# A change to a kernel

A Trainium2 kernel in raw Bass. Each change is traced through the code before it is run; then its result is given, and at the end why.

## The inputs

From the reference program:

~~~python
kernel_name = 'mk_decoder_preln_d1_seqx_r8_ec0aa5'
~~~

The reference program's inputs, by name, type and shape:

~~~text
x: float32 [2, 256, 256]
ctx_2048: float32 [2, 512, 256]
mask_BxS2_bk0: bool [2, 512]
L0_attn_Wq: float32 [256, 256]
L0_attn_bq: float32 [256]
L0_attn_Wk: float32 [256, 256]
L0_attn_bk: float32 [256]
L0_attn_Wv: float32 [256, 256]
L0_attn_bv: float32 [256]
L0_attn_Wo: float32 [256, 256]
L0_attn_bo: float32 [256]
L0_ffn_router_weight: float32 [16, 256]
L0_ffn_router_bias: float32 [16]
L0_ffn_gate_up_proj: float32 [16, 256, 512]
L0_ffn_gate_up_proj_bias: float32 [16, 512]
L0_ffn_down_proj: float32 [16, 256, 256]
L0_ffn_down_proj_bias: float32 [16, 256]
~~~

## The kernel

This version passes the check below. Parts that the changes do not touch are left out, as marked.

~~~python
import math
from contextlib import ExitStack
import concourse.bass as bass
from concourse import mybir
F32 = mybir.dt.float32
F32R = mybir.dt.float32r
BF16 = mybir.dt.bfloat16
U8 = mybir.dt.uint8
ALU = mybir.AluOpType
ACT = mybir.ActivationFunctionType
AX = mybir.AxisListType
P = 128
B, S, D = 2, 256, 256
M = 512
H, DH = 16, 16
E, F = 16, 256
TOP_K = 4
T = B * S
NC = T // P
QC = S // P
KD = D // P
KM = M // P
HG = 4
NG = H // HG
G8 = P // DH
BLK = 3
HP = 32
EPS = 1e-5
ALPHA, LIMIT = 1.702, 7.0
GLU_MAX = LIMIT / (1.0 + math.exp(-ALPHA * LIMIT))
NEG = -1e30
HUGE = 3e38
GU = 2 * F * KD
DW = D * KD
def decoder_layer(nc, x_d, ctx_d, ctxT_d, wqkv_d, wo_d, params_d, rows_d, mask_d, dbias_d, we_d, out_d):
    ctx = ExitStack()
    with ctx:
        def sb(name, shape, dt=F32):
            return ctx.enter_context(nc.sbuf_tensor(name, shape, dt))
        def sem(name):
            return ctx.enter_context(nc.semaphore(name))
        PS = ctx.enter_context(nc.psum_tensor("PS", [P, 8, 512], F32))
        first_use = ExitStack()
        x = first_use.enter_context(nc.sbuf_tensor("x", [P, NC, D], F32))
        ctxT = first_use.enter_context(nc.sbuf_tensor("ctxT", [P, B * KD, M], F32))
        wqkv = first_use.enter_context(nc.sbuf_tensor("wqkv", [P, 3, KD, D], F32))
        first_use.close()
        keys_high0 = sb("keys_high0", [P, KD, M], F32R)
        keys_low = sb("keys_low", [P, B * KD, M], F32R)
        keys_high1 = sb("keys_high1", [P, KD, M], F32R)
        rest_of_wqkv = sb("rest_of_wqkv", [P, KD, D])
        ctx_sb = sb("ctx_sb", [P, B * KM, D])
        wo = sb("wo", [P, KD, D])
        params = sb("params", [P, 4 + 4 * E + KD * E])
        rows = sb("rows", [P, 2 * D + E])
        mask8 = sb("mask8", [P, B * M], U8)
        dbias = sb("dbias", [E, D])
        raw_g = [sb(f"raw_g{i}", [P, GU]) for i in range(2)]
        raw_w = [sb(f"raw_w{i}", [P, DW]) for i in range(2)]
        bq, bk = params[:, 0:2], params[:, 2:4]
        gub = params[:, 4:4 + 4 * E].rearrange("p (e g m) -> p e g m", e=E, g=2)
        routerT = params[:, 4 + 4 * E:].rearrange("p (k e) -> p k e", k=KD)
        bv_b, bo_b, rb_b = rows[:, 0:D], rows[:, D:2 * D], rows[:, 2 * D:]
        ident = sb("ident", [P, P])
        causal = sb("causal", [P, BLK * P])
        headmask = sb("headmask", [P, G8])
        parity = sb("parity", [P, 2])
        warm = sb("warm", [P, 512], BF16)
        half = sb("half", [P, NC])
# ... lines 70 to 75 left out
        kT = sb("kT", [P, KD, T])
        qpar = sb("qpar", [P, KD, 2, T])
        vp = sb("vp", [P, NC, H, HP])
        pr = sb("pr", [P, 2, 2, BLK * P])
        pt = sb("pt", [P, 2, HG, BLK, P])
# ... lines 81 to 118 left out
        score = sb("score", [P, NC, E])
        scoreT = sb("scoreT", [E, T])
        XH = sb("XH", [P, KD, T], F32R)
        XL = sb("XL", [P, KD, T], F32R)
        WHg = [sb(f"WHg{i}", [P, KD, 2, F], F32R) for i in range(2)]
        WLg = [sb(f"WLg{i}", [P, KD, 2, F], F32R) for i in range(2)]
        WHd = [sb(f"WHd{i}", [P, KD, D], F32R) for i in range(2)]
        WLd = [sb(f"WLd{i}", [P, KD, D], F32R) for i in range(2)]
        HH = [sb(f"HH{i}", [P, KD, T], F32R) for i in range(2)]
        HL = [sb(f"HL{i}", [P, KD, T], F32R) for i in range(2)]
        bup1 = sb("bup1", [P, E, 2])
        kh, kl = ([X[0][:, m, :] for m in range(KD)] for X in (HH, HL))
        qh, ql = ([X[1][:, m, :].rearrange("p (r b q) -> p r b q", r=2, b=B) for m in range(KD)] for X in (HH, HL))
        q2 = [qpar[:, m, :, :].rearrange("p r (b c q) -> p r b c q", b=B, c=QC)[:, :, :, QC - 1, :] for m in range(KD)]
        keys_flat = qpar[:, :, :, :].rearrange("p k r t -> p (k r t)")
        pt_flat = pt[:, :, :, :, :].rearrange("p s h c q -> p (s h c q)")
        xp = [keys_flat[:, i * M:(i + 1) * M] for i in range(2)]
        xpt = [keys_flat[:, (2 + i) * M:(3 + i) * M].rearrange("p (c q) -> p c q", q=P) for i in range(2)]
        cth, ctl = [keys_high0[:, :, :], keys_high1[:, :, :]], [keys_low[:, b * KD:(b + 1) * KD, :] for b in range(B)]
        glu, upc, hid = (pt_flat[:, i * KD * T:(i + 1) * KD * T].rearrange("p (m t) -> p m t", m=KD) for i in range(3))
        acc = x3
        qkv_in = [sem(f"w{n}_in") for n in "qkv"]
        x_in = [sem(f"x_in{c}") for c in range(NC)]
        param_in, row_in, ctx_in, ctxT_in, wo_in, mask_in, dbias_in = (
            sem(n) for n in ("param_in", "row_in", "ctx_in", "ctxT_in", "wo_in", "mask_in", "dbias_in"))
        raw_g_in = [sem(f"raw_g_in{i}") for i in range(2)]
# ... lines 145 to 153 left out
        q_done, k_done, v_done = sem("q_done"), sem("k_done"), sem("v_done")
        parity_done, mask_done, causal_done = sem("parity_done"), sem("mask_done"), sem("causal_done")
        sc_done, max_done, exp_done, pT_done = sem("sc_done"), sem("max_done"), sem("exp_done"), sem("pT_done")
        pt_done = [sem(f"pt_done{j}") for j in range(2)]
        av_done, o_done = sem("av_done"), sem("o_done")
# ... lines 159 to 162 left out
        yh_done, yl_done = sem("yh_done"), sem("yl_done")
        xs_done, xbias_done, xexp_done, xpT_done = sem("xs_done"), sem("xbias_done"), sem("xexp_done"), sem("xpT_done")
        xpt_done, xav_done, x3_done = sem("xpt_done"), sem("xav_done"), sem("x3_done")
        xh_done, xl_done = sem("xh_done"), sem("xl_done")
        kh_done, kl_done, qh_done, ql_done = (sem(n) for n in ("kh_done", "kl_done", "qh_done", "ql_done"))
        logit_ps, dlog_done, elog_done, score_done = sem("logit_ps"), sem("dlog_done"), sem("elog_done"), sem("score_done")
        scoreT_ps, scoreT_done, dbias_ps = sem("scoreT_ps"), sem("scoreT_done"), sem("dbias_ps")
        whg_done, wlg_done, whd_done, wld_done = sem("whg_done"), sem("wlg_done"), sem("whd_done"), sem("wld_done")
        gu_done, glu_done, up_done, upc_done = (sem(n) for n in ("gu_done", "glu_done", "up_done", "upc_done"))
        hid_done, hh_done, hl_done, y_done, acc_done = (
            sem(n) for n in ("hid_done", "hh_done", "hl_done", "y_done", "acc_done"))
        out_done = sem("out_done")
        XS_BANK, XT_BANK, XV_BANK = (7, 2, 4, 5), (3, 4, 6, 3), (1, 2, 4, 5)
        NV = 2 * B * NG
        Q_BANK = (2, 7)
        TAIL = 2 * NG + 3
        block = ctx.enter_context(nc.Block())
        def wait(eng, s, value):
            if not isinstance(value, int) or value > 0:
                eng.wait_ge(s, value)
        LAST = E - 1
        LAST_BANK = (6, 6, 7, 0)
        PARTS = [(b, m) for b in range(B) for m in range(KD)]
        def all_experts(eng, body, last):
            for e in (0, 1):
                body(e, e, 0)
            with eng.Fori(1, E // 2 - 1) as pair:
                for slot in (0, 1):
                    body(pair * 2 + slot, slot, pair)
            body(LAST - 1, 0, LAST // 2)
            last()
# ... lines 194 to 196 left out
        def _(sp):
            for c in (0, 2):
                sp.dma_start(x[:, c, :], xv[:, c, :]).then_inc(x_in[c], 16)
            for j in (1, 0, 2):
                sp.dma_start(wqkv[:, j], wqkv_d[:, j]).then_inc(qkv_in[j], 16)
            sp.dma_start(rows[:, :], rows_d.rearrange("(a n) -> a n", a=1).to_broadcast([P, 2 * D + E])).then_inc(row_in, 16)
            for e in range(2):
                sp.dma_start(raw_g[e][:, :], we_d[e, :, 0:GU]).then_inc(raw_g_in[e], 16)
                sp.dma_start(raw_w[e][:, :], we_d[e, :, GU:]).then_inc(raw_w_in[e], 16)
            sp.dma_start(wo[:, :, :], wo_d).then_inc(wo_in, 16)
            sp.dma_start(mask8[:, :], mask_d.rearrange("(a n) -> a n", a=1).to_broadcast([P, B * M])).then_inc(mask_in, 16)
            sp.dma_start(ctxT[:, :, :], ctxT_d).then_inc(ctxT_in, 16)
            sp.dma_start(ctx_sb[:, :, :], ctx_d.rearrange("b (c p) d -> p (b c) d", p=P)).then_inc(ctx_in, 16)
            sp.dma_start(dbias[:, :], dbias_d).then_inc(dbias_in, 16)
            with sp.Fori(1, E // 2) as pair:
                for slot in (0, 1):
                    sp.wait_ge(wlg_done, pair * 2 + slot - 1)
                    expert = we_d[bass.ts(pair * 2 + slot, 1)].rearrange("e p n -> p (e n)")
                    sp.dma_start(raw_g[slot][:, :], expert[:, 0:GU]).then_inc(raw_g_in[slot], 16)
                    sp.wait_ge(wld_done, pair * 2 + slot - 1)
                    sp.dma_start(raw_w[slot][:, :], expert[:, GU:]).then_inc(raw_w_in[slot], 16)
            for c in range(NC):
                sp.wait_ge(acc_done, NC * E + c + 1)
                sp.dma_start(ov[:, c, :], acc[:, c, :]).then_inc(out_done, 16)
            sp.wait_ge(out_done, 16 * NC)
        @block.gpsimd
        def _(pool):
            step = [0]
            def link(ins):
                step[0] += 1
                ins.then_inc(const_step, 1)
                pool.wait_ge(const_step, step[0])
            g = nc.gpsimd
            g.memset(warm[:, :], 0.0).then_inc(warm_done, 1)
# ... lines 231 to 233 left out
            g.affine_select(out=ident[:, :], in_=ident[:, :], compare_op=ALU.not_equal, fill=1.0, base=0,
                            pattern=[[-1, P]], channel_multiplier=1).then_inc(ident_done, 1)
            link(g.memset(headmask[:, :], -DH ** -0.25))
            link(g.affine_select(out=headmask[:, :], in_=headmask[:, :], compare_op=ALU.is_ge, fill=0.0, base=0,
                                 pattern=[[-DH, G8]], channel_multiplier=1))
            g.affine_select(out=headmask[:, :], in_=headmask[:, :], compare_op=ALU.is_ge, fill=0.0, base=DH - 1,
                            pattern=[[DH, G8]], channel_multiplier=-1).then_inc(mask_done, 1)
            link(g.memset(causal[:, :], 0.0))
            for cols in (slice(0, P), slice(2 * P, BLK * P)):
                g.affine_select(out=causal[:, cols], in_=causal[:, cols], compare_op=ALU.is_ge, fill=-NEG, base=0,
                                pattern=[[-1, P]], channel_multiplier=1).then_inc(causal_done, 1)
            g.memset(ones_f[:, :], 1.0)
            g.memset(vp[:, :, :, DH:HP], 1.0)
            def rstds(n):
                chunks = slice((n - 1) % B * QC, (n - 1) % B * QC + QC)
                pool.wait_ge(stat_done, n + 1)
                g.tensor_tensor(rstd[:, chunks], ve[:, chunks], half[:, chunks], ALU.pow).then_inc(rstd_done, 1)
            pool.wait_ge(row_in, 16)
            for c in range(NC):
                pool.wait_ge(x_in[c], 16)
                i = g.tensor_tensor(xb[:, c, :], x[:, c, :], bo_b, ALU.add)
            i.then_inc(xb_done, 1)
            def low_gate_up(e, slot):
                wait(pool, whg_done, e + 1)
                wait(pool, gu_done, (e - 1) * 4)
                g.tensor_tensor(WLg[slot][:, :, :, :].rearrange("p k g f -> p (k g f)"), raw_g[slot][:, :],
                                WHg[slot][:, :, :, :].rearrange("p k g f -> p (k g f)").bitcast(F32), ALU.subtract
                                ).then_inc(wlg_done, 1)
            def low_down(e, slot):
                wait(pool, whd_done, e + 1)
                wait(pool, y_done, (e - 1) * 2)
                g.tensor_tensor(WLd[slot][:, :, :].rearrange("p k d -> p (k d)"), raw_w[slot][:, :],
                                WHd[slot][:, :, :].rearrange("p k d -> p (k d)").bitcast(F32), ALU.subtract
                                ).then_inc(wld_done, 1)
            def low_keys(m):
                pool.wait_ge(kh_done, m + 1)
                g.tensor_tensor(kl[m], kT[:, m, :], kh[m].bitcast(F32), ALU.subtract).then_inc(kl_done, 1)
            def masks():
                def linked(ins):
                    step[0] += 1
                    ins.then_inc(const_step, 1)
                    pool.wait_ge(const_step, step[0])
                pool.wait_ge(mask_in, 16)
                linked(g.tensor_copy(pen[:, :], mask8[:, :]))
                pool.wait_ge(valid_done, B)
                for b in range(B):
                    g.tensor_scalar(pen[:, b * M:(b + 1) * M], pen[:, b * M:(b + 1) * M], valid[:, b:b + 1], -NEG,
                                    ALU.subtract, ALU.mult).then_inc(pen_done, 1)
            def split_router():
                pool.wait_ge(param_in, 16)
                g.tensor_copy(rth, routerT).then_inc(router_high, 1)
                pool.wait_ge(router_high, 1)
                g.tensor_tensor(rtl, routerT, rth.bitcast(F32), ALU.subtract).then_inc(router_low, 1)
            def split_keys(b):
                pool.wait_ge(ctxT_in, 16)
                if b == 1:
                    pool.wait_ge(v_ps, NC)
                raw = ctxT[:, b * KD:(b + 1) * KD, :]
                g.tensor_copy(cth[b], raw).then_inc(cth_done, 1)
                pool.wait_ge(cth_done, b + 1)
                g.tensor_tensor(ctl[b], raw, cth[b].bitcast(F32), ALU.subtract).then_inc(ctl_done, 1)
            def high_gate_up(e):
                pool.wait_ge(raw_g_in[e], 16)
                g.tensor_copy(WHg[e][:, :, :, :].rearrange("p k g f -> p (k g f)"), raw_g[e][:, :]).then_inc(whg_done, 1)
            def high_down(e):
                pool.wait_ge(raw_w_in[e], 16)
                g.tensor_copy(WHd[e][:, :, :].rearrange("p k d -> p (k d)"), raw_w[e][:, :]).then_inc(whd_done, 1)
            low_keys(0)
            low_keys(1)
            high_gate_up(0)
            low_gate_up(0, 0)
            high_down(0)
            low_down(0, 0)
            high_gate_up(1)
            low_gate_up(1, 1)
            split_router()
            split_keys(0)
            masks()
            split_keys(1)
            for n in range(1, 5):
                rstds(n)
            def expert(e, slot, pair):
                if not isinstance(e, int) or e + 2 < E:
                    low_gate_up(e + 2, slot)
                if not isinstance(e, int) or e + 1 < LAST:
                    low_down(e + 1, 1 - slot)
            def last():
                pass
            all_experts(pool, expert, last)
        @block.scalar
        def _(act):
# ... lines 325 to 334 left out
            act.wait_ge(lnT_done, 1)
            a.activation(xT[:, :, 0:S], PS[:, 0, :].rearrange("p (k n) -> p k n", k=KD), ACT.Copy).then_inc(xT_done[0], 1)
            def high_gate_up(e, slot, pair):
                act.wait_ge(raw_g_in[slot], pair * 16 + 16)
                wait(act, gu_done, (e - 1) * 4)
                a.activation(WHg[slot][:, :, :, :].rearrange("p k g f -> p (k g f)"), raw_g[slot][:, :], ACT.Copy
                             ).then_inc(whg_done, 1)
            def high_down(e, slot, pair):
                act.wait_ge(raw_w_in[slot], pair * 16 + 16)
                wait(act, y_done, (e - 1) * 2)
                a.activation(WHd[slot][:, :, :].rearrange("p k d -> p (k d)"), raw_w[slot][:, :], ACT.Copy
                             ).then_inc(whd_done, 1)
            def high_keys(m):
                act.wait_ge(k_done, m + 1)
                a.activation(kh[m], kT[:, m, :], ACT.Copy).then_inc(kh_done, 1)
            def high_queries(m):
                act.wait_ge(q_done, m + 1)
                for r in range(2):
                    i = a.activation(qh[m][:, r], q2[m][:, r], ACT.Copy)
                i.then_inc(qh_done, 1)
            high_keys(0)
            high_queries(0)
            high_keys(1)
            def exps(v):
                for j in range(2):
                    act.wait_ge(max_done, 2 * v + j + 1)
                    if v >= 2:
                        act.wait_ge(pT_done, 2 * v + j - 3)
                    for qc, cols in ((0, slice(0, P)), (1, slice(P, BLK * P))):
                        i = a.activation(pr[:, v % 2, j, cols], masked[:, v % 2, j, cols], ACT.Exp,
                                         bias=nmax[:, v % 2, j, qc:qc + 1], scale=-1.0)
                    i.then_inc(exp_done, 1)
            def context_exp(c):
                act.wait_ge(xbias_done, c + 1)
                a.activation(xp[c % 2], xp[c % 2], ACT.Exp, bias=xbias[:, c:c + 1], scale=xscale[:, c:c + 1],
                             accum_out=xsum[:, c:c + 1]).then_inc(xexp_done, 1)
            def context_take(c):
                act.wait_ge(xpT_done, c + 1)
                if c >= 2:
                    act.wait_ge(xav_done, c - 1)
                a.activation(xpt[c % 2].rearrange("p h q -> p (h q)"), PS[:, XT_BANK[c], :], ACT.Copy
                             ).then_inc(xpt_done, 1)
            def turned(bank, tokens):
                n = tokens.stop - tokens.start
                return PS[:, bank, 0:KD * n].rearrange("p (k n) -> p k n", k=KD)
            def high_tokens(bank, n, tokens, done):
                act.wait_ge(lnT_done, n)
                a.activation(XH[:, :, tokens], turned(bank, tokens), ACT.Copy).then_inc(done, 1)
            for v in range(NV + 2):
                if v == 2:
                    high_queries(1)
                if v == NV - 1:
                    high_tokens(7, 4, slice(0, S), yh_done)
                if v < NV:
                    exps(v)
                if v == NV - 2:
                    w = v - 1
                    act.wait_ge(pT_done, 2 * w + 1)
                    act.wait_ge(av_done, w // 2 - 1)
                    act.wait_ge(pt_done[0], w)
                    a.activation(pt[:, w // 2 % 2, 2 * (w % 2), :, :].rearrange("p c q -> p (c q)"),
                                 PS[:, 2 * (w % 3), 0:BLK * P], ACT.Copy).then_inc(pt_done[0], 1)
                if 1 <= v <= NV:
                    w = v - 1
                    act.wait_ge(pT_done, 2 * w + 2)
                    if w >= 4:
                        act.wait_ge(av_done, w // 2 - 1)
                    a.activation(pt[:, w // 2 % 2, 2 * (w % 2) + 1, :, :].rearrange("p c q -> p (c q)"),
                                 PS[:, 2 * (w % 3) + 1, 0:BLK * P], ACT.Copy).then_inc(pt_done[1], 1)
                if v >= 3 and v % 2 == 1:
                    u = (v - 3) // 2
                    b, hg = divmod(u, NG)
                    act.wait_ge(av_done, u + 1)
                    a.activation(osum[:, hg, b * S:(b + 1) * S], PS[:, 6, 0:S], ACT.Copy).then_inc(o_done, 1)
                if v == TAIL:
                    act.wait_ge(lnT_done, 3)
                    a.activation(attT[:, :, 0:S], turned(7, slice(0, S)), ACT.Copy).then_inc(attT_done[0], 1)
                if v == NV:
                    context_exp(0)
            context_take(0)
            context_exp(1)
            def take_chunk(dst, c, bank, n, done):
                act.wait_ge(lnT_done, n)
                a.activation(dst[:, :, c * P:(c + 1) * P], PS[:, bank, 0:KD * P].rearrange("p (k n) -> p k n", k=KD), ACT.Copy
                             ).then_inc(done, 1)
            take_chunk(attT, 2, 7, 5, attT_done[1])
# ... lines 421 to 435 left out
            a.activation(elog[:, :, :], dlog[:, :, :], ACT.Tanh, scale=0.125).then_inc(elog_done, 1)
            def expert(e, slot, pair):
                def take(m):
                    act.wait_ge(gu_done, e * 4 + (2 * m + 1))
                    wait(act, hid_done, e * 2 + (m - 1))
                    a.activation(glu[:, m, :], PS[:, 2 * m, :], ACT.Gelu_apprx_sigmoid, bias=gub[:, bass.ds(e, 1), 0, m]
                                 ).then_inc(glu_done, 1)
                    act.wait_ge(gu_done, e * 4 + (2 * m + 2))
                    a.activation(upc[:, m, :], PS[:, 2 * m + 1, :], ACT.Identity, bias=bup1[:, bass.ds(e, 1), m]
                                 ).then_inc(up_done, 1)
                def high(m):
                    act.wait_ge(hid_done, e * 2 + (m + 1))
                    wait(act, y_done, (e - 1) * 2)
                    a.activation(HH[slot][:, m, :], hid[:, m, :], ACT.Copy).then_inc(hh_done, 1)
                take(0)
                take(1)
# ... lines 452 to 458 left out
                def take(b, m):
                    half_ = slice(b * S, (b + 1) * S)
                    act.wait_ge(gu_done, LAST * 4 + 2 * m + 1)
                    act.wait_ge(hid_done, LAST * KD)
                    a.activation(glu[:, m, half_], PS[:, 2 * m, half_], ACT.Gelu_apprx_sigmoid, bias=gub[:, LAST, 0, m:m + 1]
                                 ).then_inc(glu_done, 1)
                    act.wait_ge(gu_done, LAST * 4 + 2 * m + 2)
                    a.activation(upc[:, m, half_], PS[:, 2 * m + 1, half_], ACT.Identity, bias=bup1[:, LAST, m:m + 1]
                                 ).then_inc(up_done, 1)
# ... lines 468 to 472 left out
        def _(dve):
            v_ = nc.vector
            step = [0]
            def link(ins):
                step[0] += 1
                ins.then_inc(dve_step, 1)
                dve.wait_ge(dve_step, step[0])
            def row_stats(src, c):
                v_.bn_stats(stats[:, c, :], src[:, c, :]).then_inc(bn_done, 1)
            def variances(n, chunks):
                dve.wait_ge(bn_done, NC + n * QC)
                for c in chunks:
                    i = v_.bn_aggr(mv[:, c, :], stats[:, c, :])
                link(i)
                cs = slice(chunks[0], chunks[-1] + 1)
                v_.tensor_scalar(ve[:, cs], mv[:, cs, 1], EPS, None, ALU.add).then_inc(stat_done, 1)
            def normalise(src, n, chunks):
                dve.wait_ge(rstd_done, n + 1)
                for c in chunks:
                    v_.tensor_scalar(xn[:, c, :], src[:, c, :], mv[:, c, 0:1], rstd[:, c:c + 1], ALU.subtract, ALU.mult
                                     ).then_inc(xn_done, 1)
# ... lines 494 to 498 left out
                i = v_.bn_aggr(mv[:, c, :], stats[:, c, :])
            i.then_inc(stat_done, 1)
            normalise(x, 0, range(NC))
            dve.wait_ge(lnT_done, 2)
            v_.tensor_copy(xT[:, :, S:T], PS[:, 1, :].rearrange("p (k n) -> p k n", k=KD)).then_inc(xT_done[1], 1)
            def take_keys(m):
                dve.wait_ge(k_ps, m + 1)
                v_.tensor_scalar(kT[:, m, :], PS[:, 4 + m, :], bk[:, m:m + 1], DH ** -0.25, ALU.add, ALU.mult
                                 ).then_inc(k_done, 1)
            def take_queries(m):
                dve.wait_ge(q_ps, m + 1)
                for r in range(2):
                    i = v_.tensor_scalar(qpar[:, m, r, :], PS[:, Q_BANK[m], :], bq[:, m:m + 1], parity[:, r:r + 1], ALU.add, ALU.mult)
                i.then_inc(q_done, 1)
            def low_queries(m):
                dve.wait_ge(qh_done, m + 1)
                v_.tensor_tensor(ql[m], q2[m], qh[m].bitcast(F32), ALU.subtract).then_inc(ql_done, 1)
            dve.wait_ge(mask_done, 1)
            v_.tensor_reduce(parity[:, :], headmask[:, :].rearrange("p (i r) -> p r i", r=2), AX.X, ALU.add).then_inc(parity_done, 1)
            dve.wait_ge(parity_done, 1)
            dve.wait_ge(param_in, 16)
            take_keys(0)
            take_queries(0)
            low_queries(0)
            take_keys(1)
            dve.wait_ge(row_in, 16)
            def take_values(b):
                for c in range(b * QC, (b + 1) * QC):
                    dve.wait_ge(v_ps, c // 2 * 2 + 2)
                    v_.tensor_tensor(vp[:, c, :, 0:DH], PS[:, 6 + c // 2, (c % 2) * D:(c % 2 + 1) * D].rearrange("p (h d) -> p h d", d=DH),
                                     bv_b.rearrange("p (h d) -> p h d", d=DH), ALU.add).then_inc(v_done, 1)
            take_values(0)
            def outputs(b, qc, bank):
                dve.wait_ge(back_done, b * QC + qc + 1)
                heads = PS[:, bank, :].rearrange("p (h i) -> p h i", i=HP)
                link(v_.reciprocal(rsum[:, qc, :], heads[:, :, DH]))
                v_.tensor_tensor(att[:, b * QC + qc, :].rearrange("p (h i) -> p h i", i=DH), heads[:, :, 0:DH],
                                 rsum[:, qc, :].unsqueeze(2).to_broadcast([P, H, DH]), ALU.mult).then_inc(att_done, 1)
            def residual(b, j, place):
                dve.wait_ge(proj_done, b * QC + j + 1)
                link(v_.tensor_tensor(x2[:, b * QC + j, :], place, xb[:, b * QC + j, :], ALU.add))
                row_stats(x2, b * QC + j)
            def centre(b):
                cs = slice(b * QC, (b + 1) * QC)
                dve.wait_ge(bn_done, NC + (b + 1) * QC)
                for c in range(b * QC, (b + 1) * QC):
                    i = v_.bn_aggr(mv[:, c, :], stats[:, c, :])
                link(i)
                v_.tensor_scalar(ve[:, cs], mv[:, cs, 1], EPS, None, ALU.add).then_inc(stat_done, 1)
                for c in range(b * QC, (b + 1) * QC):
                    v_.tensor_scalar(xn[:, c, :], x2[:, c, :], mv[:, c, 0:1], None, ALU.subtract).then_inc(xn_done, 1)
            def context_scale(b):
                cs = slice(b * QC, (b + 1) * QC)
                dve.wait_ge(rstd_done, b + 2)
                link(v_.tensor_scalar(xscale[:, cs], rstd[:, cs], D ** -0.5, None, ALU.mult))
            def context_max(c):
                dve.wait_ge(xs_done, c + 1)
                if c >= 2:
                    dve.wait_ge(xpT_done, c - 1)
                link(v_.tensor_tensor_reduce(out=xp[c % 2], in0=PS[:, XS_BANK[c], :], in1=pen[:, c // QC * M:(c // QC + 1) * M],
                                             scale=1.0, scalar=-HUGE, op0=ALU.add, op1=ALU.max, accum_out=xmax[:, c:c + 1]))
                v_.tensor_scalar(xbias[:, c:c + 1], xmax[:, c:c + 1], -1.0, xscale[:, c:c + 1], ALU.mult, ALU.mult
                                 ).then_inc(xbias_done, 1)
            def context_weight(c):
                dve.wait_ge(xexp_done, c + 1)
                link(v_.reciprocal(xrec[:, c:c + 1], xsum[:, c:c + 1]))
                link(v_.tensor_tensor(xrv[:, c:c + 1], xrec[:, c:c + 1], valid[:, c // QC:c // QC + 1], ALU.mult))
            def context_out(c):
                dve.wait_ge(xav_done, c + 1)
                v_.scalar_tensor_tensor(out=x3[:, c, :], in0=PS[:, XV_BANK[c], 0:D], scalar=xrv[:, c:c + 1],
                                        in1=x2[:, c, :], op0=ALU.mult, op1=ALU.add).then_inc(x3_done, 1)
            def context_stats(c):
                dve.wait_ge(x3_done, c + 1)
                row_stats(x3, c)
            def low_tokens(bank, high, n, tokens, done):
                dve.wait_ge(high, n)
                count = tokens.stop - tokens.start
                v_.tensor_tensor(XL[:, :, tokens], PS[:, bank, 0:KD * count].rearrange("p (k n) -> p k n", k=KD),
                                 XH[:, :, tokens].bitcast(F32), ALU.subtract).then_inc(done, 1)
            for v in range(NV + 2):
                if v == 0:
                    dve.wait_ge(causal_done, 2)
                if v < NV:
                    for j in range(2):
                        dve.wait_ge(sc_done, 2 * v + j + 1)
                        if v >= 2:
                            dve.wait_ge(exp_done, 2 * v + j - 3)
# ... lines 586 to 590 left out
                if v == NV - 1:
                    low_tokens(7, yh_done, 1, slice(0, S), yl_done)
                if v == NV:
                    context_scale(0)
# ... lines 595 to 597 left out
                    outputs(0, 1, 7)
                if v == 1:
                    take_queries(1)
                if v == 2:
                    low_queries(1)
                if v == 3:
                    take_values(1)
                if 1 <= v <= NV and v != NV - 2:
                    w = v - 1
                    dve.wait_ge(pT_done, 2 * w + 1)
                    if w >= 4:
                        dve.wait_ge(av_done, w // 2 - 1)
                    v_.tensor_copy(pt[:, w // 2 % 2, 2 * (w % 2), :, :].rearrange("p c q -> p (c q)"),
                                   PS[:, 2 * (w % 3), 0:BLK * P]).then_inc(pt_done[0], 1)
                if v in (5, 6):
                    b = v - 5
                    dve.wait_ge(mask_in, 16)
                    v_.tensor_reduce(valid[:, b:b + 1], mask8[:, b * M:(b + 1) * M], AX.X, ALU.max).then_inc(valid_done, 1)
                if v == TAIL - 1:
                    outputs(0, 0, 7)
                if v == TAIL + 1:
                    dve.wait_ge(xb_done, 1)
                    dve.wait_ge(proj_done, QC)
                    residual(0, 0, PS[:, 7, 0:D])
                if v == TAIL + 2:
# ... lines 623 to 625 left out
            context_max(1)
            v_.tensor_scalar(bup1[:, :, :], gub[:, :, 1, :], 1.0, None, ALU.add)
            for qc in range(QC):
                outputs(1, qc, (5, 0)[qc])
# ... lines 630 to 687 left out
            def weighted_sum(e, slot, chunks):
                for c in chunks:
                    if c % 2 == 0:
                        dve.wait_ge(y_done, e * 2 + (c // 2 + 1))
                    dve.wait_ge(acc_done, e * NC + (c + 1))
                    v_.scalar_tensor_tensor(out=acc[:, c, :], in0=PS[:, 4 + 2 * slot + c // 2, (c % 2) * D:(c % 2 + 1) * D],
                                            scalar=score[:, c, bass.ds(e, 1)], in1=acc[:, c, :], op0=ALU.mult, op1=ALU.add
                                            ).then_inc(acc_done, 1)
            def expert(e, slot, pair):
                def product(m):
                    dve.wait_ge(up_done, e * 2 + (m + 1))
                    v_.tensor_scalar(upc[:, m, :], upc[:, m, :], 1.0 - LIMIT, 1.0 + LIMIT, ALU.max, ALU.min).then_inc(upc_done, 1)
                    dve.wait_ge(glu_done, e * 2 + (m + 1))
                    dve.wait_ge(upc_done, e * 2 + (m + 1))
                    wait(dve, hl_done, e * 2 + (m - 1))
                    v_.scalar_tensor_tensor(out=hid[:, m, :], in0=glu[:, m, :], scalar=GLU_MAX, in1=upc[:, m, :],
                                            op0=ALU.min, op1=ALU.mult).then_inc(hid_done, 1)
                def low(m):
                    dve.wait_ge(hh_done, e * 2 + (m + 1))
                    v_.tensor_tensor(HL[slot][:, m, :], hid[:, m, :], HH[slot][:, m, :].bitcast(F32), ALU.subtract
                                     ).then_inc(hl_done, 1)
# ... lines 709 to 722 left out
            def last():
                first = LAST * KD + 1
                def product(b, m):
                    half_, n = slice(b * S, (b + 1) * S), b * KD + m
                    dve.wait_ge(up_done, first + n)
                    v_.tensor_scalar(upc[:, m, half_], upc[:, m, half_], 1.0 - LIMIT, 1.0 + LIMIT, ALU.max, ALU.min
                                     ).then_inc(upc_done, 1)
                    dve.wait_ge(glu_done, first + n)
                    dve.wait_ge(upc_done, first + n)
                    dve.wait_ge(hl_done, LAST * KD)
                    v_.scalar_tensor_tensor(out=hid[:, m, half_], in0=glu[:, m, half_], scalar=GLU_MAX, in1=upc[:, m, half_],
                                            op0=ALU.min, op1=ALU.mult).then_inc(hid_done, 1)
                for b in range(B):
                    for m in range(KD):
# ... lines 737 to 746 left out
        def _(pe):
            t = nc.tensor
            def transposes(src, b, bank, ready, count):
                for j in range(QC):
                    pe.wait_ge(ready, count - QC + j + 1)
                    for k in range(KD):
                        i = t.transpose(PS[:, bank, (k * 2 + j) * P:(k * 2 + j + 1) * P],
                                        src[:, b * QC + j, k * P:(k + 1) * P], ident[:, :])
                i.then_inc(lnT_done, 1)
            def turn_chunk(src, c, bank):
                for k in range(KD):
                    i = t.transpose(PS[:, bank, k * P:(k + 1) * P], src[:, c, k * P:(k + 1) * P], ident[:, :])
                i.then_inc(lnT_done, 1)
            pe.wait_ge(warm_done, 1)
            def keep_warm(bank, n):
                for _ in range(n):
                    t.matmul(PS[:, bank, :], warm[:, 0:P], warm[:, :], start=True, stop=True)
# ... lines 764 to 767 left out
            def project_heads(j, m, bank, done):
                for b in range(B):
                    pe.wait_ge(xT_done[b], 1)
                    for k in range(KD):
                        i = t.matmul(PS[:, bank, b * S:(b + 1) * S], wqkv[:, j, k, m * P:(m + 1) * P], xT[:, k, b * S:(b + 1) * S],
                                     start=(k == 0), stop=(k == KD - 1))
                i.then_inc(done, 1)
            pe.wait_ge(qkv_in[1], 16)
            project_heads(1, 0, 4, k_ps)
            pe.wait_ge(qkv_in[0], 16)
            project_heads(0, 0, Q_BANK[0], q_ps)
            project_heads(1, 1, 5, k_ps)
            def project_values(b):
                for c in range(b * QC, (b + 1) * QC):
                    for k in range(KD):
                        i = t.matmul(PS[:, 6 + c // 2, (c % 2) * D:(c % 2 + 1) * D], xT[:, k, c * P:(c + 1) * P], wqkv[:, 2, k, :],
                                     start=(k == 0), stop=(k == KD - 1))
                    i.then_inc(v_ps, 1)
            pe.wait_ge(qkv_in[2], 16)
            project_values(0)
            def scores(v):
                u, pair = divmod(v, 2)
                b, hg = divmod(u, NG)
                g, r = divmod(hg, 2)
                if v in (0, 4):
                    pe.wait_ge(kl_done, g + 1)
                    pe.wait_ge(ql_done, g + 1)
                if v == 2:
                    pe.wait_ge(k_done, KD)
                if v >= 3:
                    for j in range(2):
                        pe.wait_ge(pt_done[j], v - 2)
                outs = [PS[:, 2 * (v % 3) + j, :] for j in range(2)]
                tiles = [slice(HP * (2 * pair + j), HP * (2 * pair + j + 1)) for j in range(2)]
                for out, tile in zip(outs, tiles):
                    t.matmul(out[:, 0:P], qpar[tile, g, r, b * S:b * S + P], kT[tile, g, b * S:b * S + P],
                             start=True, stop=True)
                for n, (q, k) in enumerate(((qh, kh), (ql, kh), (qh, kl))):
                    for out, tile in zip(outs, tiles):
                        i = t.matmul(out[:, P:BLK * P], q[g][tile, r, b, :], k[g][tile, b * S:(b + 1) * S],
                                     start=(n == 0), stop=(n == 2))
                        if n == 2:
                            i.then_inc(sc_done, 1)
            def turn(v):
                for j in range(2):
                    pe.wait_ge(exp_done, 2 * v + j + 1)
                    for n in range(BLK):
                        i = t.transpose(PS[:, 2 * (v % 3) + j, n * P:(n + 1) * P], pr[:, v % 2, j, n * P:(n + 1) * P], ident[:, :])
                    i.then_inc(pT_done, 1)
            def values(u):
                b, hg = divmod(u, NG)
                if u % NG == 0:
                    pe.wait_ge(v_done, QC * (b + 1))
                for j in range(2):
# ... lines 822 to 831 left out
            def turn_back(b, qc, bank):
                pe.wait_ge(o_done, (b + 1) * NG)
                for hg in range(NG):
                    i = t.transpose(PS[:, bank, hg * P:(hg + 1) * P], osum[:, hg, b * S + qc * P:b * S + (qc + 1) * P], ident[:, :])
                i.then_inc(back_done, 1)
            def project(b, places):
                for j in range(QC):
                    c = b * QC + j
                    pe.wait_ge(attT_done[b], 1 if b == 0 else j + 1)
                    for k in range(KD):
                        i = t.matmul(places[j], attT[:, k, c * P:(c + 1) * P], wo[:, k, :],
                                     start=(k == 0), stop=(k == KD - 1))
                    i.then_inc(proj_done, 1)
            def context_scores(c):
                b = c // QC
                pe.wait_ge(yl_done, 1 if b == 0 else c)
                pe.wait_ge(ctl_done, b + 1)
                n = 0
                for k in range(KD):
                    for xx, w in ((XH, cth), (XL, cth), (XH, ctl)):
                        i = t.matmul(PS[:, XS_BANK[c], :], xx[:, k, c * P:(c + 1) * P], w[b][:, k, :],
                                     start=(n == 0), stop=(n == 3 * KD - 1))
                        n += 1
                i.then_inc(xs_done, 1)
            def context_turn(c):
                pe.wait_ge(xexp_done, c + 1)
                for j in range(KM):
                    i = t.transpose(PS[:, XT_BANK[c], j * P:(j + 1) * P], xp[c % 2][:, j * P:(j + 1) * P], ident[:, :])
                i.then_inc(xpT_done, 1)
            def context_values(c, blocks=range(KM)):
                pe.wait_ge(xpt_done, c + 1)
                for j in blocks:
                    i = t.matmul(PS[:, XV_BANK[c], 0:D], xpt[c % 2][:, j, :], ctx_sb[:, (c // QC) * KM + j, :],
                                 start=(j == 0), stop=(j == KM - 1))
                if KM - 1 in blocks:
                    i.then_inc(xav_done, 1)
            def logits_of(count, chunks):
                pe.wait_ge(router_low, 1)
                pe.wait_ge(xl_done, count)
                for c in chunks:
                    for k in range(KD):
                        t.matmul(PS[:, 7, c * 2 * E:(c + 1) * 2 * E], XH[:, k, c * P:(c + 1) * P], router_parts[:, k, :],
                                 start=(k == 0), stop=False)
                        i = t.matmul(PS[:, 7, c * 2 * E:c * 2 * E + E], XL[:, k, c * P:(c + 1) * P], rth[:, k, :],
                                     start=False, stop=(k == KD - 1))
                i.then_inc(logit_ps, 1)
            for v in range(NV + 2):
                if v < NV:
                    scores(v)
                if v == 1:
                    project_heads(0, 1, Q_BANK[1], q_ps)
                if v == 3:
                    pe.wait_ge(q_done, KD)
                    project_values(1)
                if v == TAIL:
                    pe.wait_ge(att_done, 1)
                    turn_back(0, 1, 7)
                if v == TAIL + 1:
                    pe.wait_ge(wo_in, 16)
                    project(0, [PS[:, 7, j * D:(j + 1) * D] for j in range(QC)])
                if v == NV - 1:
                    transposes(xn, 0, 7, xn_done, NC + QC)
                if v == NV:
                    context_scores(0)
                if 1 <= v <= NV:
# ... lines 897 to 954 left out
            def turn_scores():
                pe.wait_ge(score_done, 1)
                for c in range(NC):
                    i = t.transpose(PS[0:E, 5, c * P:(c + 1) * P], score[:, c, :], ident[:, :])
                i.then_inc(scoreT_ps, 1)
            def gate_up(e, slot):
                pe.wait_ge(wlg_done, e + 1)
                for m in range(2):
                    for part in range(2):
                        wait(pe, glu_done if part == 0 else up_done, e * 2 + (m - 1))
                        n = 0
                        for k in range(KD):
# ... lines 967 to 986 left out
            def weighted_biases():
                pe.wait_ge(scoreT_done, 1)
                pe.wait_ge(dbias_in, 16)
                for c in range(NC):
                    t.matmul(PS[:, 6 + c // 2, (c % 2) * D:(c % 2 + 1) * D], scoreT[:, c * P:(c + 1) * P], dbias[:, :], start=True, stop=True
                             ).then_inc(dbias_ps, 1)
            def both(e, slot, pair):
                if not isinstance(e, int) or e + 1 < E:
                    gate_up(e + 1, 1 - slot)
                if isinstance(e, int) and e == 0:
                    weighted_biases()
                down(e, slot)
            def last():
                pe.wait_ge(raw_w_in[1], 16 * E // 2)
                weights = raw_w[1][:, :].rearrange("p (k d) -> p k d", k=KD)
                for c in range(NC):
                    if c % QC == 0:
                        pe.wait_ge(hid_done, LAST * KD + (c // QC + 1) * KD)
                        pe.wait_ge(acc_done, LAST * NC - NC + QC + c)
                    for k in range(KD):
                        i = t.matmul(PS[:, LAST_BANK[c], (c % 2) * D:(c % 2 + 1) * D], hid[:, k, c * P:(c + 1) * P],
                                     weights[:, k, :], start=(k == 0), stop=(k == KD - 1))
                    if c >= 1:
                        i.then_inc(y_done, 1)
            all_experts(pe, both, last)
def kernel(**inputs):
# ... lines 1013 to 1016 left out
    def rows_in(w):
        return w.reshape(-1, P, w.shape[-1]).transpose(1, 0, 2)
# ... lines 1019 to 1036 left out
    args = [nc.dram_tensor(n, v.shape, mybir.dt.from_np(v.dtype), kind="ExternalInput").ap() for n, v in arrays.items()]
    out = nc.dram_tensor("out_d", (B, S, D), F32, kind="ExternalOutput").ap()
# ... lines 1039 to 1042 left out
~~~

## The check

Each version is built for the chip and then run in the instruction-level simulator with its race detector on. The run must end, and the outputs must be finite and agree with the reference within bounds. A version can fail by a data race, a semaphore race, a deadlock, NaN or inf, wrong values, a read of memory that it has not written, or a refusal by the build. The simulator fills memory that was never written with NaN and refuses most reads of bytes that still belong to an earlier tile.

## Change 1, to the kernel above

~~~diff
--- before.py
+++ after.py
@@ -32,6 +32,8 @@
 HUGE = 3e38
 GU = 2 * F * KD
 DW = D * KD
+STEPS = 2 * NG
+PARTS3 = 3
 def decoder_layer(nc, x_d, ctx_d, ctxT_d, wqkv_d, wo_d, params_d, rows_d, mask_d, dbias_d, we_d, out_d):
     ctx = ExitStack()
     with ctx:
@@ -40,6 +42,11 @@
         def sem(name):
             return ctx.enter_context(nc.semaphore(name))
         PS = ctx.enter_context(nc.psum_tensor("PS", [P, 8, 512], F32))
+        raw_parts = ExitStack()
+        raw_ks, raw_qs = (raw_parts.enter_context(nc.sbuf_tensor(n, [P, STEPS, S], F32)) for n in ("raw_ks", "raw_qs"))
+        raw_parts.close()
+        ks, qs = (sb(n, [P, STEPS, S], F32R) for n in ("ks", "qs"))
+        k_parts, q_parts = (nc.dram_tensor(n, (KD, G8, PARTS3, DH, S), F32, kind="Internal").ap() for n in ("k_parts", "q_parts"))
         first_use = ExitStack()
         x = first_use.enter_context(nc.sbuf_tensor("x", [P, NC, D], F32))
         ctxT = first_use.enter_context(nc.sbuf_tensor("ctxT", [P, B * KD, M], F32))
@@ -128,8 +135,10 @@
         HL = [sb(f"HL{i}", [P, KD, T], F32R) for i in range(2)]
         bup1 = sb("bup1", [P, E, 2])
         kh, kl = ([X[0][:, m, :] for m in range(KD)] for X in (HH, HL))
-        qh, ql = ([X[1][:, m, :].rearrange("p (r b q) -> p r b q", r=2, b=B) for m in range(KD)] for X in (HH, HL))
-        q2 = [qpar[:, m, :, :].rearrange("p r (b c q) -> p r b c q", b=B, c=QC)[:, :, :, QC - 1, :] for m in range(KD)]
+        qh, ql = ([X[1][:, m, 0:2 * P].rearrange("p (r q) -> p r q", r=2) for m in range(KD)] for X in (HH, HL))
+        qh1, ql1 = ([X[1][:, m, S:T] for m in range(KD)] for X in (HH, HL))
+        q2 = [qpar[:, m, :, S - P:S] for m in range(KD)]
+        q1 = [qpar[:, m, 0, S:T] for m in range(KD)]
         keys_flat = qpar[:, :, :, :].rearrange("p k r t -> p (k r t)")
         pt_flat = pt[:, :, :, :, :].rearrange("p s h c q -> p (s h c q)")
         xp = [keys_flat[:, i * M:(i + 1) * M] for i in range(2)]
@@ -172,6 +181,8 @@
         hid_done, hh_done, hl_done, y_done, acc_done = (
             sem(n) for n in ("hid_done", "hh_done", "hl_done", "y_done", "acc_done"))
         out_done = sem("out_done")
+        parts_zero, parts_out, parts_done = sem("parts_zero"), sem("parts_out"), sem("parts_done")
+        parts_in = [sem(f"parts_in{m}") for m in range(KD)]
         XS_BANK, XT_BANK, XV_BANK = (7, 2, 4, 5), (3, 4, 6, 3), (1, 2, 4, 5)
         NV = 2 * B * NG
         Q_BANK = (2, 7)
@@ -208,6 +219,19 @@
             sp.dma_start(ctxT[:, :, :], ctxT_d).then_inc(ctxT_in, 16)
             sp.dma_start(ctx_sb[:, :, :], ctx_d.rearrange("b (c p) d -> p (b c) d", p=P)).then_inc(ctx_in, 16)
             sp.dma_start(dbias[:, :], dbias_d).then_inc(dbias_in, 16)
+            sp.wait_ge(parts_zero, 2)
+            for m in range(KD):
+                sp.wait_ge(kl_done, m + 1)
+                for a, part in enumerate((kl[m], kh[m], kh[m])):
+                    sp.dma_start(k_parts[m, :, a], part[:, S:T].bitcast(F32)).then_inc(parts_out, 16)
+                sp.wait_ge(ql_done, 2 * m + 2)
+                for a, part in enumerate((qh1[m], qh1[m], ql1[m])):
+                    sp.dma_start(q_parts[m, :, a], part.bitcast(F32)).then_inc(parts_out, 16)
+                sp.wait_ge(parts_out, (m + 1) * 2 * PARTS3 * 16)
+                for rows_of, parts in ((raw_ks, k_parts), (raw_qs, q_parts)):
+                    for j in range(2):
+                        sp.dma_start(rows_of[64 * j:64 * j + PARTS3 * DH, m * NG:(m + 1) * NG, :],
+                                     parts[m, j * NG:(j + 1) * NG].rearrange("t a d n -> (a d) t n")).then_inc(parts_in[m], 16)
             with sp.Fori(1, E // 2) as pair:
                 for slot in (0, 1):
                     sp.wait_ge(wlg_done, pair * 2 + slot - 1)
@@ -244,6 +268,8 @@
                                 pattern=[[-1, P]], channel_multiplier=1).then_inc(causal_done, 1)
             g.memset(ones_f[:, :], 1.0)
             g.memset(vp[:, :, :, DH:HP], 1.0)
+            g.memset(raw_ks[:, :, :], 0.0).then_inc(parts_zero, 1)
+            g.memset(raw_qs[:, :, :], 0.0).then_inc(parts_zero, 1)
             def rstds(n):
                 chunks = slice((n - 1) % B * QC, (n - 1) % B * QC + QC)
                 pool.wait_ge(stat_done, n + 1)
@@ -298,14 +324,20 @@
             def high_down(e):
                 pool.wait_ge(raw_w_in[e], 16)
                 g.tensor_copy(WHd[e][:, :, :].rearrange("p k d -> p (k d)"), raw_w[e][:, :]).then_inc(whd_done, 1)
+            def take_parts(m):
+                pool.wait_ge(parts_in[m], 4 * 16)
+                for whole, raw in ((ks, raw_ks), (qs, raw_qs)):
+                    g.tensor_copy(whole[:, m * NG:(m + 1) * NG, :], raw[:, m * NG:(m + 1) * NG, :]).then_inc(parts_done, 1)
             low_keys(0)
             low_keys(1)
             high_gate_up(0)
             low_gate_up(0, 0)
             high_down(0)
             low_down(0, 0)
+            take_parts(0)
             high_gate_up(1)
             low_gate_up(1, 1)
+            take_parts(1)
             split_router()
             split_keys(0)
             masks()
@@ -348,10 +380,10 @@
                 act.wait_ge(k_done, m + 1)
                 a.activation(kh[m], kT[:, m, :], ACT.Copy).then_inc(kh_done, 1)
             def high_queries(m):
-                act.wait_ge(q_done, m + 1)
-                for r in range(2):
-                    i = a.activation(qh[m][:, r], q2[m][:, r], ACT.Copy)
-                i.then_inc(qh_done, 1)
+                act.wait_ge(q_done, 2 * m + 1)
+                a.activation(qh[m], q2[m], ACT.Copy).then_inc(qh_done, 1)
+                act.wait_ge(q_done, 2 * m + 2)
+                a.activation(qh1[m], q1[m], ACT.Copy).then_inc(qh_done, 1)
             high_keys(0)
             high_queries(0)
             high_keys(1)
@@ -392,14 +424,14 @@
                     act.wait_ge(pT_done, 2 * w + 1)
                     act.wait_ge(av_done, w // 2 - 1)
                     act.wait_ge(pt_done[0], w)
-                    a.activation(pt[:, w // 2 % 2, 2 * (w % 2), :, :].rearrange("p c q -> p (c q)"),
+                    a.activation(pt[:, w // 2 % 2, w % 2, :, :].rearrange("p c q -> p (c q)"),
                                  PS[:, 2 * (w % 3), 0:BLK * P], ACT.Copy).then_inc(pt_done[0], 1)
                 if 1 <= v <= NV:
                     w = v - 1
                     act.wait_ge(pT_done, 2 * w + 2)
                     if w >= 4:
                         act.wait_ge(av_done, w // 2 - 1)
-                    a.activation(pt[:, w // 2 % 2, 2 * (w % 2) + 1, :, :].rearrange("p c q -> p (c q)"),
+                    a.activation(pt[:, w // 2 % 2, w % 2 + 2, :, :].rearrange("p c q -> p (c q)"),
                                  PS[:, 2 * (w % 3) + 1, 0:BLK * P], ACT.Copy).then_inc(pt_done[1], 1)
                 if v >= 3 and v % 2 == 1:
                     u = (v - 3) // 2
@@ -508,11 +540,13 @@
             def take_queries(m):
                 dve.wait_ge(q_ps, m + 1)
                 for r in range(2):
-                    i = v_.tensor_scalar(qpar[:, m, r, :], PS[:, Q_BANK[m], :], bq[:, m:m + 1], parity[:, r:r + 1], ALU.add, ALU.mult)
+                    i = v_.tensor_scalar(qpar[:, m, r, 0:S], PS[:, Q_BANK[m], 0:S], bq[:, m:m + 1], parity[:, r:r + 1], ALU.add, ALU.mult)
                 i.then_inc(q_done, 1)
+                v_.tensor_scalar(q1[m], PS[:, Q_BANK[m], S:T], bq[:, m:m + 1], -DH ** -0.25, ALU.add, ALU.mult).then_inc(q_done, 1)
             def low_queries(m):
-                dve.wait_ge(qh_done, m + 1)
-                v_.tensor_tensor(ql[m], q2[m], qh[m].bitcast(F32), ALU.subtract).then_inc(ql_done, 1)
+                for n, (low, q, high) in enumerate(((ql[m], q2[m], qh[m]), (ql1[m], q1[m], qh1[m]))):
+                    dve.wait_ge(qh_done, 2 * m + n + 1)
+                    v_.tensor_tensor(low, q, high.bitcast(F32), ALU.subtract).then_inc(ql_done, 1)
             dve.wait_ge(mask_done, 1)
             v_.tensor_reduce(parity[:, :], headmask[:, :].rearrange("p (i r) -> p r i", r=2), AX.X, ALU.add).then_inc(parity_done, 1)
             dve.wait_ge(parity_done, 1)
@@ -607,7 +641,7 @@
                     dve.wait_ge(pT_done, 2 * w + 1)
                     if w >= 4:
                         dve.wait_ge(av_done, w // 2 - 1)
-                    v_.tensor_copy(pt[:, w // 2 % 2, 2 * (w % 2), :, :].rearrange("p c q -> p (c q)"),
+                    v_.tensor_copy(pt[:, w // 2 % 2, w % 2, :, :].rearrange("p c q -> p (c q)"),
                                    PS[:, 2 * (w % 3), 0:BLK * P]).then_inc(pt_done[0], 1)
                 if v in (5, 6):
                     b = v - 5
@@ -791,20 +825,29 @@
                 g, r = divmod(hg, 2)
                 if v in (0, 4):
                     pe.wait_ge(kl_done, g + 1)
-                    pe.wait_ge(ql_done, g + 1)
+                    pe.wait_ge(ql_done, 2 * g + 1)
                 if v == 2:
                     pe.wait_ge(k_done, KD)
+                if v in (2 * NG, 3 * NG):
+                    pe.wait_ge(parts_done, 2 * g + 2)
                 if v >= 3:
                     for j in range(2):
                         pe.wait_ge(pt_done[j], v - 2)
                 outs = [PS[:, 2 * (v % 3) + j, :] for j in range(2)]
-                tiles = [slice(HP * (2 * pair + j), HP * (2 * pair + j + 1)) for j in range(2)]
+                if b == 1:
+                    whole = [slice(64 * j, 64 * j + PARTS3 * DH) for j in range(2)]
+                    t4 = g * NG + pair * 2 + r
+                    for out, tile in zip(outs, whole):
+                        t.matmul(out[:, P:BLK * P], qs[tile, t4, P:S], ks[tile, t4, :], start=True, stop=True)
+                    for out, tile in zip(outs, whole):
+                        t.matmul(out[:, 0:P], qs[tile, t4, 0:P], ks[tile, t4, 0:P], start=True, stop=True).then_inc(sc_done, 1)
+                    return
+                tiles = [slice(HP * (pair + 2 * j), HP * (pair + 2 * j + 1)) for j in range(2)]
                 for out, tile in zip(outs, tiles):
-                    t.matmul(out[:, 0:P], qpar[tile, g, r, b * S:b * S + P], kT[tile, g, b * S:b * S + P],
-                             start=True, stop=True)
+                    t.matmul(out[:, 0:P], qpar[tile, g, r, 0:P], kT[tile, g, 0:P], start=True, stop=True)
                 for n, (q, k) in enumerate(((qh, kh), (ql, kh), (qh, kl))):
                     for out, tile in zip(outs, tiles):
-                        i = t.matmul(out[:, P:BLK * P], q[g][tile, r, b, :], k[g][tile, b * S:(b + 1) * S],
+                        i = t.matmul(out[:, P:BLK * P], q[g][tile, r, :], k[g][tile, 0:S],
                                      start=(n == 0), stop=(n == 2))
                         if n == 2:
                             i.then_inc(sc_done, 1)
@@ -881,7 +924,7 @@
                 if v == 1:
                     project_heads(0, 1, Q_BANK[1], q_ps)
                 if v == 3:
-                    pe.wait_ge(q_done, KD)
+                    pe.wait_ge(q_done, 2 * KD)
                     project_values(1)
                 if v == TAIL:
                     pe.wait_ge(att_done, 1)
~~~

### Trace

1. The diff, in order.
   - Constants: `STEPS = 8`, `PARTS3 = 3`.
   - Memory: `raw_ks`/`raw_qs` [128, 8, 256] F32, closed, then `ks`/`qs` F32R; DRAM `k_parts`/`q_parts` (2, 8, 3, 16, 256).
   - Views: `qh/ql` shrink to columns 0:256; `qh1/ql1` take 256:512; `q2` is batch 0 only; `q1` is batch 1 in `qpar[:, m, 0, S:T]`.
   - Semaphores: `parts_zero`, `parts_out`, `parts_done`, `parts_in[0..1]`.
   - SP: 12 DMAs out and 8 back. Pool: two memsets and `take_parts`.
   - ACT and DVE: queries in two pieces, so `q_done`, `qh_done`, `ql_done` count 2 per m; `pt` index becomes `w % 2` and `w % 2 + 2`.
   - PE: new waits, a batch 1 path, tiles `pair + 2*j`, and `q_done` wait 4.

2. Aliasing. Each raw tensor is 8*256*4 = 8192 bytes per partition. After `raw_parts.close()`, `ks` takes the bytes of `raw_ks` and `qs` those of `raw_qs`. `take_parts(m)` copies `raw[:, 4m:4m+4]` to `whole[:, 4m:4m+4]`, the same element at the same address. Does take 0 disturb rows landing for m=1? Steps 0..3 and 4..7 are disjoint. The copy covers all 128 partitions while the DMAs fill 0:48 and 64:112; rows 48:64 and 112:128 hold zeros from the memset, so no NaN is read.

3. Memset against DMA. Both memsets increment `parts_zero`; SP waits for 2 before any transfer. Pool later waits on `parts_in`, so its own read of the zeroed rows is also ordered through SP. That respects the Trainium skill's GPSIMD reference, which says consecutive Pool instructions form no barrier between cores.

4. Outgoing DMAs. For m=0, SP waits `kl_done` 1; `low_keys` waited on `kh_done` 1, so both key parts exist. `ql_done` 2 follows DVE's wait on `qh_done` 2, so `qh1[0]` and `ql1[0]` exist. Six DMAs give 96 on `parts_out`, and the wait is 1*2*3*16 = 96. For m=1 it is 192, with exactly twelve issued by then. The DMA page says only the full count means data landed; each wait equals every increment issued so far, so no later transfer can fill in for an earlier one. The DRAM read-back is therefore ordered.

5. Shapes. `k_parts[m, :, a]` is (8, 16, 256) against an SBUF source [128, 256]: 32768 elements each, partition p = t*16+d in the same walk. The SBUF side keeps partitions in dim 0. Whether the builder insists on equal dimension lists is not stated by the Trainium skill, and no printed line decides it. The return source `"t a d n -> (a d) t n"` merges a (stride 4096) with d (stride 256): 16*256 = 4096, legal, giving (48, 4, 256), equal to the destination. Four DMAs per m make 64; Pool waits `4 * 16`.

6. Head mapping. Batch 0, v=0: tiles 0 and 2, heads t=0 and 4. Batch 1, v=8: g=0, r=0, pair=0, t4=0; rows 0:48 hold t=0 and rows 64:112 hold t=4. v=15: u=7, hg=3, g=1, r=1, pair=1, t4=4+2+1=7; rows hold t=3 and 7 of g=1. In general t = 4j+2*pair+r, tile pair+2j. `pt` now stores j=0 at `w % 2` and j=1 at `w % 2 + 2`, on DVE, on ACT and in the `NV - 2` branch: the same tile index. The body of `values` is partly left out, so how it pairs its `pt_done` waits with tile indices is not visible.

7. Arithmetic. Key rows (kl, kh, kh) against query rows (qh, qh, ql) give kl·qh + kh·qh + kh·ql, the three products of before. Scaling: `parity` held -16**-0.25 = -0.5 on selected heads; `q1` multiplies by `-DH ** -0.25` = -0.5 after adding `bq`. No parity mask is needed since each 48-row block holds one head. Chunk 0 takes queries 0:P and keys 0:P, chunk 1 queries P:S and all keys, in the same columns as before.

8. PE legality. 48 rows start at 0 or 64, legal row starts, both operands alike and F32R, written through a rounding copy. Outputs are 256 and 128 columns inside one bank. The second `start=True` clears bits of the bank but not data, as the PSUM page states, and nothing accumulates afterwards. The two row tiles use banks 2*(v%3) and 2*(v%3)+1, so no bank is shared. `sc_done` rises twice per v, after each bank's last matmul.

9. Query waits. ACT waits `q_done` 1, 2 for m=0 and 3, 4 for m=1; DVE waits `qh_done` the same way. PE at v=0 waits `ql_done` 1, at v=4 waits 3. Could `scores(1)` overwrite bank 2 while DVE still reads it for `q1[0]`? The `q1` instruction stands before `ql[0]` on DVE; the PSUM page calls its queue strict FIFO, and the Vector page pictures it with the next op held until the pipe empties. `ql_done` 1 therefore follows that bank read. Bank 7 is covered by `q_done` 4 ahead of `project_values(1)`.

10. Is there a cycle? PE v=8 waits `parts_done` 2 and v=12 waits 4. `take_parts(1)` needs `ql_done` 4, which DVE gives at v=2 after ACT's `high_queries(1)` at v=2, fed by DVE's `take_queries(1)` and PE's projection at v=1. Pool stands still meanwhile, but `masks`, `split_keys` and `rstds` serve later rounds; DVE's v=5 and 6 only produce `valid_done`. SP needs nothing from rounds past v=2 there, and both experts' weights are issued earlier. No cycle closes.

11. Reuse. `HH/HL` are rewritten from expert 0 on; `parts_out` 192, then `parts_in[1]`, `parts_done` 4 and PE v=12 order the DMA reads first. `qpar[:, m, 1, S:T]` is now unwritten; the scores read only `0:P`, `q2` and `q1`, and `xp` is written by `context_max` before `ACT.Exp` reads it. SBUF grows 16 KiB; the printed tensors reach about 152 KiB, but several declarations are hidden, so a total cannot be formed.

12. Weighing. No printed line yields a fault. The riskiest new access is the PE read of `ks`/`qs` over raw DMA landing bytes; `pe.wait_ge(parts_done, 2 * g + 2)`, behind `parts_in[m]` at 64, closes it. Remaining doubt lies in hidden space, the hidden `values` body and the builder's view of the unequal DMA shapes. The forecast is a pass.

Verdict before the run: it passes the check (chance of passing: 77 in 100).

### Result

The version passed the check. It also gave the right result on a Trainium2 chip.

## Why change 1 passed

A near version read memory that it had not written, or went out of bounds:

~~~text
RuntimeError: Attempt to read data for sbuf tensor x (id: 6) accessed memory that's potentially conflicting with
  - raw_ks (line 51, 
~~~

From that version to this one:

~~~diff
--- before.py
+++ after.py
@@ -43,4 +43,9 @@
             return ctx.enter_context(nc.semaphore(name))
         PS = ctx.enter_context(nc.psum_tensor("PS", [P, 8, 512], F32))
+        raw_parts = ExitStack()
+        raw_ks, raw_qs = (raw_parts.enter_context(nc.sbuf_tensor(n, [P, STEPS, S], F32)) for n in ("raw_ks", "raw_qs"))
+        raw_parts.close()
+        ks, qs = (sb(n, [P, STEPS, S], F32R) for n in ("ks", "qs"))
+        k_parts, q_parts = (nc.dram_tensor(n, (KD, G8, PARTS3, DH, S), F32, kind="Internal").ap() for n in ("k_parts", "q_parts"))
         first_use = ExitStack()
         x = first_use.enter_context(nc.sbuf_tensor("x", [P, NC, D], F32))
@@ -48,9 +53,4 @@
         wqkv = first_use.enter_context(nc.sbuf_tensor("wqkv", [P, 3, KD, D], F32))
         first_use.close()
-        raw_parts = ExitStack()
-        raw_ks, raw_qs = (raw_parts.enter_context(nc.sbuf_tensor(n, [P, STEPS, S], F32)) for n in ("raw_ks", "raw_qs"))
-        raw_parts.close()
-        ks, qs = (sb(n, [P, STEPS, S], F32R) for n in ("ks", "qs"))
-        k_parts, q_parts = (nc.dram_tensor(n, (KD, G8, PARTS3, DH, S), F32, kind="Internal").ap() for n in ("k_parts", "q_parts"))
         keys_high0 = sb("keys_high0", [P, KD, M], F32R)
         keys_low = sb("keys_low", [P, B * KD, M], F32R)
~~~

The risky spot is where `raw_ks` and `raw_qs` get their bytes. The code shows tensors opened after a close reusing the closed bytes. Here `raw_parts.close()` is followed at once by `ks` and `qs`, two tensors of 8192 bytes per partition like the raw pair. These keep those 16384 bytes, so `first_use` starts above them. `x`, `ctxT` and `wqkv` (4096 + 8192 + 6144 = 18432 bytes) lie exactly under `keys_high0`, `keys_low`, `keys_high1` and `rest_of_wqkv`.

In the near version the raw block stood after `first_use.close()`. `raw_ks` then covered all of `x` and the first half of `ctxT`; `raw_qs` covered the other half and 4096 bytes of `wqkv`. No printed line orders `g.memset(raw_ks[:, :, :], 0.0)` after the loads and last reads of `x`, and Pool issues it before its own read of `x` for `xb`. The message names a read of `x` against `raw_ks`, not the reading instruction; the memset as writer is likely. The deciding rule, from code and message, is that bytes may be shared only if the first tenant's last read of them precedes the new write, or is made by the same instruction at the same addresses.

Within the raw pair, `pool.wait_ge(parts_in[m], 4 * 16)` puts each rounding copy after its four transfers.

The trace in hindsight. The forecast was right. Steps 2, 4 and 5 carry most of it: identical addresses for raw and rounded tensors, and full counts of 96, 192 and 64. No step asked what else could share the raw bytes, so the placement ahead of `first_use`, on which the near version fails, stayed unexamined.

Step 9 is false in "with the next op held until the pipe empties": the Vector page's held model needs a differing start quadrant, and `q1` and `ql[0]` use start quadrant 0 throughout. Step 7 is false for columns 0:P in "the three products of before": there the old code made one F32 product of `qpar` and `kT`, and batch 1 now replaces it with the three-part sum.

The result settles the doubts over hidden space, the unequal DMA shapes of step 5 and the head order in the left-out `values` body of step 6: the build accepted them and the values agreed, on the chip too.

To carry over. When a change adds an early-written buffer to a kernel that reuses SBUF by closing an allocation scope, list which tensors get its bytes before and after the close, and check that each one's last read of those bytes is ordered before the new first write, a memset included, or is made by the same instruction at the same addresses.
